# A change to a kernel

A Trainium2 kernel in raw Bass. Each change is traced through the code before it is run; then its result is given, and at the end why.

## The inputs

From the reference program:

~~~python
kernel_name = 'mk_sandwich_d1_jaxref_r4_866f90'
~~~

The reference program's inputs, by name, type and shape:

~~~text
L0_attn_hidden_states: float32 [8, 512, 512]
L0_attn_q_w: float32 [512, 512]
L0_attn_q_b: float32 [512]
L0_attn_k_w: float32 [32, 512]
L0_attn_k_b: float32 [32]
L0_attn_v_w: float32 [32, 512]
L0_attn_v_b: float32 [32]
L0_attn_o_w: float32 [512, 512]
L0_attn_o_b: float32 [512]
L0_ffn_router_weight: float32 [8, 512]
L0_ffn_gate_up_proj: float32 [8, 704, 512]
L0_ffn_down_proj: float32 [8, 512, 352]
L0_ffn_sh_gate_w: float32 [1408, 512]
L0_ffn_sh_up_w: float32 [1408, 512]
L0_ffn_sh_down_w: float32 [512, 1408]
L0_ffn_shared_gate_w: float32 [1, 512]
~~~

## The kernel

This version passes the check below. Parts that the changes do not touch are left out, as marked.

~~~python
import concourse.bass as bass
from concourse import mybir
from contextlib import ExitStack
F32 = mybir.dt.float32
F32R = mybir.dt.float32r
BF16 = mybir.dt.bfloat16
I32 = mybir.dt.int32
U32 = mybir.dt.uint32
ALU = mybir.AluOpType
ACT = mybir.ActivationFunctionType
AX_X = mybir.AxisListType.X
P = 128
S = 512
NB = 8
D = 512
C = D // P
QT = S // P
H = 16
HD = D // H
HG = P // HD
E = 8
# ... lines 22 to 27 left out
TS = 512
# ... lines 29 to 36 left out
        self.engine, self.sem, self.n = engine, sem, 0
# ... lines 38 to 41 left out
class InverseStd:
    STEPS = 4 * NEWTON + 1
# ... lines 44 to 51 left out
        self.bias = sb("bias" + name, [P, QT])
# ... lines 53 to 59 left out
    def await_stats(self, n, tiles=QT):
        self.nc.vector.wait_ge(self.row_six, QT * n + tiles)
    def aggregate(self, tiles=range(QT)):
        for i in tiles:
            last = self.nc.vector.bn_aggr(self.mean_var[:, i, :], self.stats[:, i, :])
        if tiles[-1] == QT - 1:
            last.then_inc(self.row_var, 1)
    def halve(self, n):
        self.nc.vector.wait_ge(self.row_var, 3 * n + 1)
        self.nc.vector.tensor_scalar(self.half[:], self.mean_var[:, :, 1], EPS, 0.5, ALU.add,
                                     ALU.mult).then_inc(self.row_var, 1)
    def shift_bits(self, n):
        self.nc.vector.wait_ge(self.row_var, 3 * n + 2)
        self.nc.vector.tensor_scalar(self.bits[:].bitcast(I32), self.half[:].bitcast(I32), 1, None,
                                     ALU.logical_shift_right).then_inc(self.row_var, 1)
    def guess(self, n):
        self.nc.vector.wait_ge(self.row_var, 3 * n + 3)
        self.nc.vector.tensor_scalar(self.t[:, 2, :].bitcast(I32), self.bits[:].bitcast(I32), -1.0, MAGIC,
                                     ALU.mult, ALU.add).then_inc(self.guessed, 1)
    def refine(self, n):
        zero, three_halves = self.constants[:, 0, :], self.constants[:, 1, :]
        a, b, y = self.t[:, 0, :], self.t[:, 1, :], self.t[:, 2, :]
        at = self.STEPS * n
        self.nc.gpsimd.wait_ge(self.guessed, n + 1)
        def step(out, in0, in1, op):
            nonlocal at
            at += 1
            self.nc.gpsimd.tensor_tensor(out, in0, in1, op).then_inc(self.newton, 1)
            self.nc.gpsimd.wait_ge(self.newton, at)
        for k in range(NEWTON):
            step(a, y, y, ALU.mult)
            step(b, a, self.half[:], ALU.mult)
            step(a, three_halves, b, ALU.subtract)
            y_next = self.rstd[:] if k == NEWTON - 1 else y
            step(y_next, y, a, ALU.mult)
        step(b, self.mean_var[:, :, 0], self.rstd[:], ALU.mult)
        self.nc.gpsimd.tensor_tensor(self.bias[:], zero, b, ALU.subtract).then_inc(self.ready, 1)
def build_attention(nc, x, wq, wvk, wo, wr, qb, vkb, ob, x1_out, xn_out, logits, idf, idb, mask, norm_constants):
    ctx = ExitStack()
    with ctx:
        def sb(name, shape, dt=F32):
            return ctx.enter_context(nc.sbuf_tensor("at_" + name, shape, dt))
        def sem(name):
            return ctx.enter_context(nc.semaphore("at_" + name))
        wq_s = [sb(f"wq{j}", [P, C, D], F32R) for j in range(2)]
        wvk_s = [sb(f"wvk{j}", [P, C, 2 * HD], F32R) for j in range(2)]
        wo_s = [sb(f"wo{j}", [P, C, D], F32R) for j in range(2)]
        wr_s = [sb(f"wr{j}", [P, C, R], F32R) for j in range(2)]
        qb_s = sb("qb", [P, C])
        vkb_s = sb("vkb", [2 * HD, 1])
        vks_s = sb("vks", [2 * HD, 1])
        vkbs_s = sb("vkbs", [2 * HD, 1])
        ob_s = sb("ob", [P, D])
        x_in = sb("x_in", [P, QT, D])
        x_res = sb("x_res", [P, QT, D])
        y = sb("y", [P, QT, D])
        xn2 = sb("xn2", [P, QT, D])
        xT = [sb(f"xT{j}", [P, C, S], F32R) for j in range(2)]
        vk = sb("vk", [2 * HD, S])
        vk_h = [sb(f"vk_h{j}", [2 * HD, S], F32R) for j in range(2)]
        q_h = [[sb(f"q_h{j}{r}", [P, S], F32R) for j in range(2)] for r in range(2)]
# ... lines 121 to 137 stand in the diff
        x_in_s, x_res_s = sem("x_in_s"), sem("x_res_s")
        q_moved = [sem(f"q_moved{c}") for c in range(C)]
        q_spilled = [sem(f"q_spilled{c}") for c in range(C)]
# ... lines 141 to 163 stand in the diff
            turn(0, True, False)
            with engine.Fori(1, NB - 1) as b:
                turn(b, False, False)
            turn(NB - 1, False, True)
        def seq(dram, b):
            return dram[bass.ds(b, 1)].rearrange("o p t d -> p (o t) d")
        @block.sync
        def _(sp):
            sp.dma_start(y[:], wq).then_inc(w_in, 16)
            sp.dma_start(xn2[:], wo).then_inc(w_in, 16)
            sp.dma_start(x_in[:], seq(x, 0)).then_inc(x_in_s, 16)
            sp.dma_start(x_res[:, :, 0:2 * HD], wvk).then_inc(w_in, 16)
            sp.dma_start(x_res[:, :, 2 * HD:2 * HD + R], wr).then_inc(w_in, 16)
            sp.dma_start(qb_s[:], qb).then_inc(b_in, 16)
            sp.dma_start(vkb_s[:], vkb).then_inc(b_in, 16)
            sp.dma_start(ob_s[:], ob.partition_broadcast(P)).then_inc(b_in, 16)
            def store_x1(n):
                sp.wait_ge(x1_ready, QT * n + QT)
                sp.dma_start(seq(x1_out, n), y[:]).then_inc(x1_stored, 16)
            def store_xn(n):
                sp.wait_ge(xn_ready, QT * n + QT)
                sp.dma_start(seq(xn_out, n), xn2[:]).then_inc(xn_stored, 16)
            def move_qkv(n):
                sp.wait_ge(qkv_lo, 5 * n + 1)
                for at, half in ((0, 0), (1, 0), (2, 1)):
                    sp.dma_start(Ks[HD * at:HD * at + HD, :].bitcast(F32),
                                 vk_h[half][HD:2 * HD, :].bitcast(F32)).then_inc(k_moved, 16)
                for c in range(C + 1):
                    if c < C:
                        sp.wait_ge(qkv_lo, 5 * n + 2 + c)
                        for half in range(2):
                            sp.dma_start(q_dram[half, c], q_h[c % 2][half][:].bitcast(F32)).then_inc(q_spilled[c], 16)
                    if c > 0:
                        sp.wait_ge(q_spilled[c - 1], 32 * n + 32)
                        for at, half in ((0, 0), (1, 1), (2, 0)):
                            sp.dma_start(Qs[HD * at:HD * at + HD, HG * (c - 1):HG * c, :].bitcast(F32),
                                         q_dram[half, c - 1].rearrange("(g d) t -> d g t", g=HG)
                                         ).then_inc(q_moved[c - 1], 16)
            move_qkv(0)
            sp.wait_ge(w_split, 4)
            sp.dma_start(x_res[:], seq(x, 0)).then_inc(x_res_s, 16)
            def turn(b, first, last):
                if not last:
                    sp.wait_ge(xT1_ps, C * b + C)
                    sp.dma_start(x_in[:], seq(x, b + 1)).then_inc(x_in_s, 16)
                if not first:
                    sp.wait_ge(x1_ready, QT * b)
                    sp.dma_start(x_res[:], seq(x, b)).then_inc(x_res_s, 16)
# ... lines 212 to 218 stand in the diff
            store_xn(NB - 1)
            sp.wait_ge(x1_stored, 16 * NB)
            sp.wait_ge(xn_stored, 16 * NB)
        @block.tensor
        def _(pe):
            def split_product(out, w, x_, cols, xcols):
                n = 0
                for c in range(C):
                    for i, j in PASSES:
                        last = nc.tensor.matmul(out, w[i][:, c, cols], x_[j][:, c, xcols],
                                                start=(n == 0), stop=(n == 3 * C - 1))
                        n += 1
                return last
            def transpose_x(src, c, out, done):
                for t in range(QT):
                    last = nc.tensor.transpose(out[:, t * P:(t + 1) * P], src[:, t, c * P:(c + 1) * P], idf[:])
                last.then_inc(done, 1)
            def project_qkv(n, u, start=False):
                if u == 0:
# ... lines 238 to 249 stand in the diff
                pe.wait_ge(qkv_lo, 5 * n + 1)
                for j in range(QT):
# ... lines 252 to 267 stand in the diff
                pe.wait_ge(lgT_ready, n + 1)
                for t in range(QT):
                    last = nc.tensor.matmul(S_ps[2][:, t * R:(t + 1) * R], lgT[:, t * P:(t + 1) * P],
                                            idf[0:R, 0:R], start=True, stop=True)
                last.then_inc(lg_ps, 1)
            def turn(b, first, last):
                for s in range(H + 3):
                    if s < H:
                        if s == 0:
                            pe.wait_ge(k_moved, 48 * b + 48)
                            pe.wait_ge(v_ready, b + 1)
                            if not first:
# ... lines 280 to 313 stand in the diff
                    if s == H + 1 and not last:
                        for u in (2, 3, 4):
                            project_qkv(b + 1, u)
# ... lines 317 to 340 stand in the diff
                    pe.wait_ge(OT_lo, C * b + c + 1)
                    if c == 0 and not last:
# ... lines 343 to 359 stand in the diff
            dve.wait_ge(b_in, 48)
            nc.vector.memset(vks_s[HD:2 * HD, :], SCALE)
            nc.vector.memset(vks_s[0:HD, :], 1.0).then_inc(w_split, 1)
            dve.wait_ge(w_split, 1)
            nc.vector.tensor_tensor(vkbs_s[:], vkb_s[:], vks_s[:], ALU.mult).then_inc(w_split, 1)
            def whole_norm(k, n, src, ready):
                for i in range(QT):
                    dve.wait_ge(ready, QT * n + i + 1)
                    norm[k].row_stats(src, i)
                norm[k].await_stats(n)
                norm[k].aggregate()
                norm[k].halve(n)
                norm[k].shift_bits(n)
                norm[k].guess(n)
            def low_x(n, c, ps, hi_sem, lo_sem):
                dve.wait_ge(hi_sem, C * n + c + 1)
                nc.vector.tensor_tensor(xT[1][:, c, :], ps[:], xT[0][:, c, :].bitcast(F32),
                                        ALU.subtract).then_inc(lo_sem, 1)
            def low_qkv(n, u):
                dve.wait_ge(qkv_hi, 5 * n + u + 1)
                if u == 0:
                    nc.vector.tensor_copy(vk_h[0][:], vk[:]).then_inc(halved, 1)
                    dve.wait_ge(halved, n + 2)
                    nc.vector.tensor_tensor(vk_h[1][:], vk[:], vk_h[0][:].bitcast(F32),
# ... lines 384 to 390 stand in the diff
                dve.wait_ge(v_ps, n + 1)
                nc.vector.tensor_copy(V[:], T_ps[0][:, 0:QT * HD].rearrange("p (t d) -> p t d", t=QT)).then_inc(v_ready, 1)
            dve.wait_ge(x_in_s, 16)
            for i in range(QT):
                norm[0].row_stats(x_in, i)
            norm[0].await_stats(0)
            norm[0].aggregate()
            norm[0].halve(0)
            norm[0].shift_bits(0)
            norm[0].guess(0)
            dve.wait_ge(w_in, 64)
            for src, dst in ((y[:], wq_s), (xn2[:], wo_s), (x_res[:, :, 0:2 * HD], wvk_s),
                             (x_res[:, :, 2 * HD:2 * HD + R], wr_s)):
                last = nc.vector.tensor_copy(dst[0][:], src)
            last.then_inc(halved, 1)
            dve.wait_ge(halved, 1)
            for src, dst in ((y[:], wq_s), (xn2[:], wo_s), (x_res[:, :, 0:2 * HD], wvk_s),
                             (x_res[:, :, 2 * HD:2 * HD + R], wr_s)):
# ... lines 409 to 415 stand in the diff
            def take_projection(n):
                dve.wait_ge(x1_stored, 16 * n)
                dve.wait_ge(xn_ready, QT * n)
                dve.wait_ge(projected, QT * n + QT)
                for i in range(QT):
                    last = nc.vector.tensor_tensor(y[:, i, :], O_ps[i][:], ob_s[:], ALU.add)
                    last.then_inc(y_ready, 1)
            def take_logits(n):
# ... lines 424 to 502 stand in the diff
            def normalize(dst, src, k, n, i, done):
                act.wait_ge(norm[k].ready, n + 1)
                nc.scalar.activation(dst[:, i, :], src[:, i, :], ACT.Identity, bias=norm[k].bias[:, i:i + 1],
                                     scale=norm[k].rstd[:, i:i + 1]).then_inc(done, 1)
            def high_x(n, c, ps, ps_sem, hi_sem):
                act.wait_ge(ps_sem, C * n + c + 1)
                nc.scalar.activation(xT[0][:, c, :], ps[:], ACT.Copy).then_inc(hi_sem, 1)
            def high_qkv(n, u, start=False):
                act.wait_ge(qkv_ps, 5 * n + u + 1)
                if u == 0:
                    if start:
                        act.wait_ge(w_split, 2)
                    else:
                        act.wait_ge(k_moved, 48 * n)
                    nc.scalar.activation(vk[:], S_ps[0][0:2 * HD, :], ACT.Identity, bias=vkbs_s[:],
                                         scale=vks_s[:]).then_inc(qkv_hi, 1)
                else:
                    if u > 2:
# ... lines 521 to 557 stand in the diff
                            act.wait_ge(mixed, C * b + g - 1)
# ... lines 559 to 602 stand in the diff
                normalize(y, y, 1, NB - 1, i, y_normed)
            act.wait_ge(xn_stored, 16 * NB - 16)
# ... lines 605 to 630 stand in the diff
    with ctx:
        def sb(name, shape, dt=F32):
            return ctx.enter_context(nc.sbuf_tensor("ro_" + name, shape, dt))
        def sem(name):
            return ctx.enter_context(nc.semaphore("ro_" + name))
        first_place = sb("first_place", [P, E])
        slots_before = sb("slots_before", [P, E])
# ... lines 638 to 641 left out
        before = sb("before", [P, P], BF16)
        ones = sb("ones", [P, P], BF16)
# ... lines 644 to 652 left out
        tiles = [sb(f"tiles{k}", [P, E]) for k in range(2)]
# ... lines 654 to 664 left out
        constants, shifted, exponentials = sem("constants"), sem("shifted"), sem("exponentials")
# ... lines 666 to 674 left out
        def _(pool):
# ... lines 676 to 686 left out
        def _(act):
# ... lines 688 to 691 left out
        def _(pe):
# ... lines 693 to 703 left out
        def _(dve):
            steps = Steps(dve, own)
            dve.wait_ge(constants, 2)
            scores = logits[:, :, 0:E]
# ... lines 708 to 715 left out
            for k in range(2):
                src = prob if k == 0 else t2
# ... lines 718 to 782 left out
        self.nc, self.pe, self.rows, self.xT, self.act = nc, pe, rows, xT, act
# ... lines 784 to 810 left out
    def transpose_x(self, src, c, idf):
        ps = self.gate_up_ps[1 - c // 2][c % 2]
        for t in range(QT):
            last = self.nc.tensor.transpose(ps[:, t * P:(t + 1) * P], src[:, t, c * P:(c + 1) * P], idf[:])
        last.then_inc(self.s["xT_done"], 1)
def high_x(nc, n, c, xT, gate_up_ps, s):
    nc.scalar.wait_ge(s["xT_done"], C * n + c + 1)
    nc.scalar.activation(xT[0][:, c, :], gate_up_ps[1 - c // 2][c % 2][:], ACT.Copy).then_inc(s["xT_hi"], 1)
def low_x(nc, n, c, xT, gate_up_ps, s):
    nc.vector.wait_ge(s["xT_hi"], C * n + c + 1)
    nc.vector.tensor_tensor(xT[1][:, c, :], gate_up_ps[1 - c // 2][c % 2][:], xT[0][:, c, :].bitcast(F32),
                            ALU.subtract).then_inc(s["xT_lo"], 1)
# ... lines 823 to 843 left out
def build_experts(nc, xn, gu, dn, ys, token_of_slot, tile_expert, idf):
    ctx = ExitStack()
    with ctx:
        def sb(name, shape, dt=F32):
            return ctx.enter_context(nc.sbuf_tensor("ex_" + name, shape, dt))
        def sem(name):
            return ctx.enter_context(nc.semaphore("ex_" + name))
# ... lines 851 to 857 left out
        index = [sb(f"index{r}", [P, QT], U32) for r in range(2)]
        xT = [sb(f"xT{j}", [P, C, TS], F32R) for j in range(2)]
# ... lines 860 to 862 left out
        bank = [ctx.enter_context(nc.psum_tensor(f"ex_bank{i}", [P, 512], F32)) for i in range(8)]
# ... lines 864 to 871 left out
        def piece(which, k, src, halves, j=None):
# ... lines 873 to 882 left out
        def _(sp):
# ... lines 884 to 901 left out
        def _(pool):
# ... lines 903 to 920 left out
        def _(pe):
# ... lines 922 to 960 left out
        def _(act):
# ... lines 962 to 984 left out
        def _(dve):
# ... lines 986 to 1001 left out
def build_shared(nc, xn, shg, shu, shd, ys, x1, out, gate, weight, slot, idf, norm_constants):
    ctx = ExitStack()
    with ctx:
        def sb(name, shape, dt=F32):
            return ctx.enter_context(nc.sbuf_tensor("sh_" + name, shape, dt))
        def sem(name):
            return ctx.enter_context(nc.semaphore("sh_" + name))
# ... lines 1009 to 1013 left out
        x_in = sb("x_in", [P, QT, D])
        xT = [sb(f"xT{j}", [P, C, TS], F32R) for j in range(2)]
# ... lines 1016 to 1019 left out
        index = sb("index", [P, 2, QT], U32)
        scales = sb("scales", [P, 3, QT])
        norm = InverseStd(nc, sb, sem, "", norm_constants)
        bank = [ctx.enter_context(nc.psum_tensor(f"sh_bank{i}", [P, 512], F32)) for i in range(8)]
# ... lines 1024 to 1026 left out
        x_in_s, x1_in, stored = sem("x_in_s"), sem("x1_in"), sem("stored")
# ... lines 1028 to 1039 left out
        def _(sp):
# ... lines 1041 to 1061 left out
        def _(pe):
# ... lines 1063 to 1090 left out
        def _(act):
# ... lines 1092 to 1102 left out
            def normalize(b):
                for i in range(QT):
                    act.wait_ge(norm.ready, b + 1)
                    nc.scalar.activation(f[:, i, :], f[:, i, :], ACT.Identity, bias=norm.bias[:, i:i + 1],
                                         scale=norm.rstd[:, i:i + 1]).then_inc(normed, 1)
            def turn(b, last, begun=0):
# ... lines 1109 to 1117 left out
                for i in range(QT):
                    act.wait_ge(s["out_done"], QT * b + i + 1)
                    nc.scalar.activation(f[:, i, :], out_ps[i][:], ACT.Copy,
                                         scale=scales[:, 2, i:i + 1]).then_inc(s["out_taken"], 1)
# ... lines 1122 to 1127 left out
        def _(dve):
# ... lines 1129 to 1171 left out
        def _(pool):
# ... lines 1173 to 1188 left out
def build_constants(nc, idf, idb, mask, norm_constants):
    with nc.semaphore("made") as made, nc.Block() as block:
        @block.gpsimd
        def _(pool):
# ... lines 1193 to 1204 left out
def build_layer(nc, x, wq, wvk, wo, wr, qb, vkb, ob, gu, dn, shg, shu, shd, out):
# ... lines 1206 to 1210 left out
    with ExitStack() as ctx:
        def sb(name, shape, dt=F32):
            return ctx.enter_context(nc.sbuf_tensor(name, shape, dt))
        idf, idb, mask = sb("idf", [P, P]), sb("idb", [P, P], BF16), sb("mask", [P, P], BF16)
# ... lines 1215 to 1256 left out
~~~

## The check

Each version is built for the chip and then run in the instruction-level simulator with its race detector on. The run must end, and the outputs must be finite and agree with the reference within bounds. A version can fail by a data race, a semaphore race, a deadlock, NaN or inf, wrong values, a read of memory that it has not written, or a refusal by the build. The simulator fills memory that was never written with NaN and refuses most reads of bytes that still belong to an earlier tile. The race detector takes semaphore waits and drains, with what follows from them, as order. Queue order serves between TensorE's matmuls and transposes, except in the row-tile case below; on another engine it does not order a compute instruction's write after an earlier compute instruction's read, whatever the distance. It also counts as data races, when nothing orders them, two engines on one PSUM bank and 32-partition quadrant, reads included; two matmuls from different row tiles of one tiling mode into one bank and quadrant; and two Pool instructions in which different Q7 cores both read or both write the same 16 partitions, the cores being counted from each operand's start partition. A wait on an engine's compute instruction covers its earlier compute instructions. Most reads of SBUF or PSUM bytes last written under another tensor's name are refused, padding included.

## Change 1, to the kernel above

~~~diff
--- before.py
+++ after.py
@@ -121,17 +121,21 @@
         Qs = sb("Qs", [3 * HD, H, S], F32R)
         Ks = sb("Ks", [3 * HD, S], F32R)
         V = sb("V", [P, QT, HD])
+        ones_f = sb("ones_f", [P, QT, HD])
         PW = QT * (QT + 1) // 2 * P
-        Pb = [sb(f"P{r}", [P, PW]) for r in range(3)]
+        minus_max = [sb(f"minus_max{r}", [P, QT, P], F32R) for r in range(3)]
         PT = [sb(f"PT{r}", [P, HG, PW]) for r in range(2)]
         OT = [sb(f"OT{j}", [P, C, S], F32R) for j in range(2)]
         nmax = sb("nmax", [P, 3, QT])
-        rsum = sb("rsum", [P, 3, QT])
-        rinv = sb("rinv", [P, 3, QT])
+        over_sum = sb("over_sum", [P, S])
+        mixed_f = sb("mixed_f", [P, S])
+        ones = sb("ones", [P, P], F32R)
         norm = [InverseStd(nc, sb, sem, f"_{of}", norm_constants) for of in ("x", "projection", "x1")]
         lgT = y[0:R, 0, :]
         bank = [ctx.enter_context(nc.psum_tensor(f"at_bank{i}", [P, 512], F32)) for i in range(8)]
-        S_ps, T_ps, A_ps = bank[0:4], bank[4:7], bank[7]
+        S_ps, T_ps = bank[0:3], bank[4:7]
+        sum_ps, A_ps = bank[3], bank[7]
+        X_ps = bank[0:4]
         O_ps = [bank[4], bank[5], bank[6], bank[7]]
         w_in, w_split = sem("w_in"), sem("w_split")
         b_in = sem("b_in")
@@ -141,23 +145,22 @@
         k_moved = sem("k_moved")
         q_dram = nc.dram_tensor("q_dram", (2, C, P, S), F32, kind="Internal").ap()
         x1_stored, xn_stored = sem("x1_stored"), sem("xn_stored")
-        scores, transposed, mixed, projected = sem("scores"), sem("transposed"), sem("mixed"), sem("projected")
+        scores, shifted, mixed, projected = sem("scores"), sem("shifted"), sem("mixed"), sem("projected")
         xT1_ps, qkv_ps, v_ps, xT2_ps = sem("xT1_ps"), sem("qkv_ps"), sem("v_ps"), sem("xT2_ps")
         rt_ps, lg_ps = sem("rt_ps"), sem("lg_ps")
-        halved, inverted = sem("halved"), sem("inverted")
-        max_ready, p_scaled, xT1_lo, xT2_lo, OT_lo = (sem("max_ready"), sem("p_scaled"), sem("xT1_lo"),
-                                                      sem("xT2_lo"), sem("OT_lo"))
+        halved, inverted, mixed_taken = sem("halved"), sem("inverted"), sem("mixed_taken")
+        max_ready, xT1_lo, xT2_lo, OT_lo = sem("max_ready"), sem("xT1_lo"), sem("xT2_lo"), sem("OT_lo")
         qkv_lo, v_ready, y_ready, lg_ready = sem("qkv_lo"), sem("v_ready"), sem("y_ready"), sem("lg_ready")
-        p_ready, pt_ready, xT1_hi, xT2_hi, OT_hi = (sem("p_ready"), sem("pt_ready"), sem("xT1_hi"),
-                                                    sem("xT2_hi"), sem("OT_hi"))
+        pt_ready, xT1_hi, xT2_hi, OT_hi = sem("pt_ready"), sem("xT1_hi"), sem("xT2_hi"), sem("OT_hi")
         qkv_hi, x_normed, y_normed, xn_ready, lgT_ready = (sem("qkv_hi"), sem("x_normed"), sem("y_normed"),
                                                            sem("xn_ready"), sem("lgT_ready"))
-        x1_ready = sem("x1_ready")
-        POFF = [i * (i + 1) // 2 * P for i in range(QT)]
-        TBANK = [(0, 0), (1, 0), (2, 0), (1, (QT - 1) * P)]
+        x1_ready, diagonal_ready, ones_ready = sem("x1_ready"), sem("diagonal_ready"), sem("ones_ready")
+        S_UNITS = [((2, 0), (0, (QT - 1) * P)), ((3, 0),), ((1, 0),)]
+        T_UNITS = [((0, 0),), ((1, 0), (3, (QT - 1) * P)), ((2, 0),)]
         TOFF = [0, QT * P, 2 * QT * P, (2 * QT - 1) * P]
+        TFROM = [0, QT * P, 2 * QT * P]
         TW = [QT * P, QT * P, 2 * P]
-        TFROM = [0, QT * P, 2 * QT * P]
+        UNIT_PS = [S_ps[0], S_ps[1], S_ps[2], S_ps[0], S_ps[1]]
         AV_STEP = [HG * g + HG + 2 for g in range(C)]
         block = ctx.enter_context(nc.Block())
         def turns(engine, turn):
@@ -212,7 +215,7 @@
                     store_x1(b - 1)
                     store_xn(b - 1)
                 if not last:
-                    sp.wait_ge(scores, H * QT * b + H * QT)
+                    sp.wait_ge(shifted, 3 * H * b + 3 * H)
                     move_qkv(b + 1)
             turns(sp, turn)
             store_x1(NB - 1)
@@ -238,12 +241,12 @@
                     pe.wait_ge(xT1_lo, C * n + C)
                     if start:
                         pe.wait_ge(w_split, 4)
-                if u == 4:
-                    pe.wait_ge(qkv_lo, 5 * n + 1)
+                if u >= 3:
+                    pe.wait_ge(qkv_lo, 5 * n + u - 2)
                 if u == 0:
                     last = split_product(S_ps[0][0:2 * HD, :], wvk_s, xT, slice(0, 2 * HD), slice(0, S))
                 else:
-                    last = split_product(S_ps[u % 4][:], wq_s, xT, slice((u - 1) * P, u * P), slice(0, S))
+                    last = split_product(UNIT_PS[u][:], wq_s, xT, slice((u - 1) * P, u * P), slice(0, S))
                 last.then_inc(qkv_ps, 1)
             def transpose_v(n):
                 pe.wait_ge(pt_ready, 3 * H * n)
@@ -252,16 +255,17 @@
                     last = nc.tensor.matmul(T_ps[0][:, j * HD:(j + 1) * HD], vk[0:HD, j * P:(j + 1) * P],
                                             idf[0:HD, 0:HD], start=True, stop=True)
                 last.then_inc(v_ps, 1)
+            pe.wait_ge(ones_ready, 2)
             pe.wait_ge(x_normed, QT)
             for c in range(C):
-                transpose_x(x_in, c, S_ps[c], xT1_ps)
+                transpose_x(x_in, c, X_ps[c], xT1_ps)
             for u in range(5):
                 project_qkv(0, u, True)
             transpose_v(0)
-            def transpose_xn(n):
+            def transpose_xn(n, chunks):
                 pe.wait_ge(xn_ready, QT * n + QT)
-                for c in range(C):
-                    transpose_x(xn2, c, S_ps[c], xT2_ps)
+                for c in chunks:
+                    transpose_x(xn2, c, X_ps[c], xT2_ps)
             def route(n):
                 pe.wait_ge(xT2_lo, C * n + C)
                 split_product(S_ps[0][0:R, :], wr_s, xT, slice(0, R), slice(0, S)).then_inc(rt_ps, 1)
@@ -280,34 +284,39 @@
                                 pe.wait_ge(lg_ready, b - 1)
                         if s % HG == 0:
                             pe.wait_ge(q_moved[s // HG], 48 * b + 48)
-                        for i in range(QT):
+                        for u, tiles in enumerate(S_UNITS):
                             if s > 0:
-                                pe.wait_ge(p_ready, H * QT * b + QT * (s - 1) + i + 1)
-                            n = (i + 1) * P
-                            nc.tensor.matmul(S_ps[i][:, 0:n], Qs[:, s, i * P:(i + 1) * P], Ks[:, 0:n],
-                                             start=True, stop=False)
-                            nc.tensor.matmul(S_ps[i][:, i * P:n], idb[:], mask[:],
-                                             start=False, stop=True).then_inc(scores, 1)
+                                pe.wait_ge(max_ready, 3 * H * b + 3 * (s - 1) + u + 1)
+                            for i, col in tiles:
+                                n = (i + 1) * P
+                                nc.tensor.matmul(S_ps[u][:, col:col + n], Qs[:, s, i * P:(i + 1) * P], Ks[:, 0:n],
+                                                 start=True, stop=False)
+                                lastt = nc.tensor.matmul(S_ps[u][:, col + i * P:col + n], idb[:], mask[:],
+                                                         start=False, stop=True)
+                            lastt.then_inc(scores, 1)
                     if s == H and not last:
                         pe.wait_ge(x_normed, QT * b + 2 * QT)
-                        pe.wait_ge(p_ready, H * QT * b + H * QT)
+                        pe.wait_ge(max_ready, 3 * H * b + 3 * H)
+                        pe.wait_ge(mixed_taken, C * b + C - 1)
                         for c in range(C):
-                            transpose_x(x_in, c, S_ps[c], xT1_ps)
+                            transpose_x(x_in, c, X_ps[c], xT1_ps)
                     if 2 <= s < H + 2:
                         h = s - 2
-                        pe.wait_ge(p_scaled, H * b + h + 1)
-                        for tb, tiles in ((0, (0,)), (1, (1, 3)), (2, (2,))):
+                        pe.wait_ge(diagonal_ready, H * b + h + 1)
+                        for tb, tiles in enumerate(T_UNITS):
                             if h > 0:
                                 pe.wait_ge(pt_ready, 3 * H * b + 3 * (h - 1) + tb + 1)
                             elif not first:
                                 pe.wait_ge(y_ready, QT * b)
-                            for j in tiles:
-                                for i in range(j, QT):
-                                    col = TBANK[j][1] + (i - j) * P
-                                    src = POFF[i] + j * P
-                                    lastt = nc.tensor.transpose(T_ps[tb][:, col:col + P],
-                                                                Pb[h % 3][:, src:src + P], idf[:])
-                            lastt.then_inc(transposed, 1)
+                            for j, col in tiles:
+                                n = (QT - j) * P
+                                nc.tensor.matmul(T_ps[tb][:, col:col + n], Ks[:, j * P:(j + 1) * P], Qs[:, h, j * P:S],
+                                                 start=True, stop=False)
+                                nc.tensor.matmul(T_ps[tb][:, col:col + P], mask[:], idb[:], start=False, stop=False)
+                                lastt = nc.tensor.matmul(T_ps[tb][:, col:col + n], ones[:],
+                                                         minus_max[h % 3][:, j:QT, :].rearrange("p i k -> p (i k)"),
+                                                         start=False, stop=True)
+                            lastt.then_inc(shifted, 1)
                     if s == H and not last:
                         project_qkv(b + 1, 0)
                         project_qkv(b + 1, 1)
@@ -317,24 +326,20 @@
                     if s in AV_STEP:
                         g = AV_STEP.index(s)
                         pe.wait_ge(pt_ready, 3 * H * b + 3 * HG * (g + 1))
-                        if not first:
-                            if g == 0:
-                                pe.wait_ge(y_ready, QT * b)
                         if g > 0:
-                            pe.wait_ge(OT_lo, C * b + g)
-                        for j in range(QT):
-                            for k in range(HG):
-                                lastt = nc.tensor.matmul(
-                                    A_ps[HD * k:HD * k + HD, j * P:S], V[:, j, :],
-                                    PT[g % 2][:, k, TOFF[j]:TOFF[j] + (QT - j) * P],
-                                    start=(j == 0), stop=(j == QT - 1), tile_position=(0, HD * k))
+                            pe.wait_ge(mixed_taken, C * b + g)
+                        for weights, out in ((V, A_ps), (ones_f, sum_ps)):
+                            for j in range(QT):
+                                for k in range(HG):
+                                    lastt = nc.tensor.matmul(
+                                        out[HD * k:HD * k + HD, j * P:S], weights[:, j, :],
+                                        PT[g % 2][:, k, TOFF[j]:TOFF[j] + (QT - j) * P],
+                                        start=(j == 0), stop=(j == QT - 1), tile_position=(0, HD * k))
                         lastt.then_inc(mixed, 1)
                 if not first:
                     if not last:
                         pe.wait_ge(qkv_lo, 5 * b + 10)
-                    else:
-                        pe.wait_ge(p_ready, H * QT * b + H * QT)
-                    transpose_xn(b - 1)
+                    transpose_xn(b - 1, range(C - 1))
                 if not last:
                     transpose_v(b + 1)
                 for c in range(C):
@@ -343,17 +348,18 @@
                         pe.wait_ge(v_ready, b + 2)
                     for i in range(QT):
                         if c == 0 and i == QT - 1:
-                            pe.wait_ge(OT_lo, C * b + C)
+                            pe.wait_ge(mixed_taken, C * b + C)
                         for n, (j, k) in enumerate(PASSES):
                             lastt = nc.tensor.matmul(O_ps[i][:], OT[j][:, c, i * P:(i + 1) * P], wo_s[k][:, c, :],
                                                      start=(c == 0 and n == 0), stop=(c == C - 1 and n == 2))
                         if c == C - 1:
                             lastt.then_inc(projected, 1)
                 if not first:
+                    transpose_xn(b - 1, [C - 1])
                     route(b - 1)
             turns(pe, turn)
             pe.wait_ge(lg_ready, NB - 1)
-            transpose_xn(NB - 1)
+            transpose_xn(NB - 1, range(C))
             route(NB - 1)
         @block.vector
         def _(dve):
@@ -384,7 +390,7 @@
                                             ALU.subtract).then_inc(qkv_lo, 1)
                 else:
                     r = (u - 1) % 2
-                    nc.vector.scalar_tensor_tensor(out=q_h[r][1][:], in0=S_ps[u % 4][:], scalar=qb_s[:, u - 1:u],
+                    nc.vector.scalar_tensor_tensor(out=q_h[r][1][:], in0=UNIT_PS[u][:], scalar=qb_s[:, u - 1:u],
                                                    in1=q_h[r][0][:].bitcast(F32), op0=ALU.add,
                                                    op1=ALU.subtract).then_inc(qkv_lo, 1)
             def take_v(n):
@@ -409,7 +415,7 @@
                 last = nc.vector.tensor_tensor(dst[1][:], src, dst[0][:].bitcast(F32), ALU.subtract)
             last.then_inc(w_split, 2)
             for c in range(C):
-                low_x(0, c, S_ps[c], xT1_hi, xT1_lo)
+                low_x(0, c, X_ps[c], xT1_hi, xT1_lo)
             for u in range(5):
                 low_qkv(0, u)
             take_v(0)
@@ -424,79 +430,74 @@
                 dve.wait_ge(lg_ps, n + 1)
                 nc.vector.tensor_copy(logits[:, bass.ds(QT * n, QT), :],
                                       S_ps[2][:, 0:QT * R].rearrange("p (t r) -> p t r", t=QT)).then_inc(lg_ready, 1)
+            def scale_mixed(n, g):
+                dve.wait_ge(mixed, C * n + g + 1)
+                nc.vector.reciprocal(over_sum[:], sum_ps[:]).then_inc(inverted, 1)
+                dve.wait_ge(inverted, C * n + g + 1)
+                nc.vector.tensor_tensor(mixed_f[:], A_ps[:], over_sum[:], ALU.mult).then_inc(mixed_taken, 1)
             def low_mixed(n, g):
                 dve.wait_ge(OT_hi, C * n + g + 1)
-                nc.vector.tensor_tensor(OT[1][:, g, :], A_ps[:], OT[0][:, g, :].bitcast(F32),
+                nc.vector.tensor_tensor(OT[1][:, g, :], mixed_f[:], OT[0][:, g, :].bitcast(F32),
                                         ALU.subtract).then_inc(OT_lo, 1)
-            def invert(n, h):
-                dve.wait_ge(p_ready, H * QT * n + QT * h + QT)
-                nc.vector.reciprocal(rinv[:, h % 3, :], rsum[:, h % 3, :]).then_inc(inverted, 1)
             def turn(b, first, last):
                 if not first:
                     take_projection(b - 1)
-                for s in range(H + 1):
-                    norms = []
-                    if not first:
-                        norms += [(1, b - 1, y, y_ready, 0), (2, b - 1, y, x1_ready, 8)]
-                    if not last:
-                        norms.append((0, b + 1, x_in, x_in_s, 4))
-                    if s < H:
-                        ending = [(k, n) for k, n, _, _, at in norms if s == at + QT]
-                        for i in range(QT):
-                            if i == 0:
-                                for k, n in ending:
-                                    norm[k].await_stats(n)
-                            dve.wait_ge(scores, H * QT * b + QT * s + i + 1)
-                            nc.vector.tensor_reduce(nmax[:, s % 3, i:i + 1], S_ps[i][:, 0:(i + 1) * P], AX_X,
-                                                    ALU.max, negate=True).then_inc(max_ready, 1)
-                            if i == 1 and s >= 1:
-                                invert(b, s - 1)
+                norms = []
+                if not first:
+                    norms += [(1, b - 1, y, y_ready, 0), (2, b - 1, y, x1_ready, 10)]
+                if not last:
+                    norms.append((0, b + 1, x_in, x_in_s, 4))
+                for s in range(H):
+                    ending = [(k, n) for k, n, _, _, at in norms if s == at + QT]
+                    for u, tiles in enumerate(S_UNITS):
+                        if u == 0:
                             for k, n in ending:
-                                if i == 0:
-                                    norm[k].aggregate()
-                                elif i == 1:
-                                    norm[k].halve(n)
-                                elif i == 2:
-                                    norm[k].shift_bits(n)
-                                else:
-                                    norm[k].guess(n)
-                    if s >= 1:
-                        h = s - 1
-                        if s == H:
-                            invert(b, h)
-                        dve.wait_ge(inverted, H * b + h + 1)
-                        for i in range(QT):
-                            o = POFF[i]
-                            last_ = nc.vector.tensor_scalar(Pb[h % 3][:, o:o + (i + 1) * P],
-                                                            Pb[h % 3][:, o:o + (i + 1) * P],
-                                                            rinv[:, h % 3, i:i + 1], None, ALU.mult)
-                        last_.then_inc(p_scaled, 1)
+                                norm[k].await_stats(n)
+                            if s >= 3:
+                                dve.wait_ge(diagonal_ready, H * b + s - 2)
+                            elif not first:
+                                dve.wait_ge(diagonal_ready, H * b)
+                        dve.wait_ge(scores, 3 * H * b + 3 * s + u + 1)
+                        for i, col in tiles:
+                            last_ = nc.vector.tensor_reduce(nmax[:, s % 3, i:i + 1], S_ps[u][:, col:col + (i + 1) * P],
+                                                            AX_X, ALU.max, negate=True)
+                        last_.then_inc(max_ready, 1)
+                        for k, n in ending:
+                            (norm[k].aggregate, lambda: norm[k].halve(n), lambda: norm[k].shift_bits(n))[u]()
                     for k, n, src, ready, at in norms:
                         if at <= s < at + QT:
                             i = s - at
                             dve.wait_ge(ready, 16 * n + 16 if k == 0 else QT * n + i + 1)
                             norm[k].row_stats(src, i)
-                    if s - 1 in AV_STEP[:3]:
-                        low_mixed(b, AV_STEP.index(s - 1))
+                    for k, n in ending:
+                        norm[k].guess(n)
+                    if s - 1 in AV_STEP:
+                        scale_mixed(b, AV_STEP.index(s - 1))
+                    if s - 2 in AV_STEP:
+                        low_mixed(b, AV_STEP.index(s - 2))
+                if AV_STEP[C - 2] == H - 2:
+                    low_mixed(b, C - 2)
                 if not last:
                     for c in range(C):
-                        low_x(b + 1, c, S_ps[c], xT1_hi, xT1_lo)
+                        low_x(b + 1, c, X_ps[c], xT1_hi, xT1_lo)
                     for u in range(5):
                         low_qkv(b + 1, u)
-                low_mixed(b, 3)
+                scale_mixed(b, C - 1)
+                low_mixed(b, C - 1)
                 if not first:
-                    for c in range(C):
-                        low_x(b - 1, c, S_ps[c], xT2_hi, xT2_lo)
+                    for c in range(C - 1):
+                        low_x(b - 1, c, X_ps[c], xT2_hi, xT2_lo)
                 if not last:
                     take_v(b + 1)
                 if not first:
+                    low_x(b - 1, C - 1, X_ps[C - 1], xT2_hi, xT2_lo)
                     take_logits(b - 1)
             turns(dve, turn)
             take_projection(NB - 1)
             whole_norm(1, NB - 1, y, y_ready)
             whole_norm(2, NB - 1, y, x1_ready)
             for c in range(C):
-                low_x(NB - 1, c, S_ps[c], xT2_hi, xT2_lo)
+                low_x(NB - 1, c, X_ps[c], xT2_hi, xT2_lo)
             take_logits(NB - 1)
         @block.scalar
         def _(act):
@@ -521,37 +522,26 @@
                         act.wait_ge(q_spilled[u - 3], 32 * n + 32)
                     elif not start:
                         act.wait_ge(q_spilled[u + 1], 32 * n)
-                    nc.scalar.activation(q_h[(u - 1) % 2][0][:], S_ps[u % 4][:], ACT.Identity,
+                    nc.scalar.activation(q_h[(u - 1) % 2][0][:], UNIT_PS[u][:], ACT.Identity,
                                          bias=qb_s[:, u - 1:u]).then_inc(qkv_hi, 1)
             for i in range(QT):
                 normalize(x_in, x_in, 0, 0, i, x_normed)
             for c in range(C):
-                high_x(0, c, S_ps[c], xT1_ps, xT1_hi)
+                high_x(0, c, X_ps[c], xT1_ps, xT1_hi)
             for u in range(5):
                 high_qkv(0, u, True)
             def high_mixed(n, g, start=False):
-                act.wait_ge(mixed, C * n + g + 1)
+                act.wait_ge(mixed_taken, C * n + g + 1)
                 if g == 0 and not start:
                     act.wait_ge(projected, QT * n)
-                nc.scalar.activation(OT[0][:, g, :], A_ps[:], ACT.Copy).then_inc(OT_hi, 1)
+                nc.scalar.activation(OT[0][:, g, :], mixed_f[:], ACT.Copy).then_inc(OT_hi, 1)
             def take_lgT(n):
                 act.wait_ge(rt_ps, n + 1)
                 act.wait_ge(x1_stored, 16 * n + 16)
                 nc.scalar.activation(lgT, S_ps[0][0:R, :], ACT.Copy).then_inc(lgT_ready, 1)
             def turn(b, first, last):
-                def exp(s, i):
-                    act.wait_ge(max_ready, H * QT * b + QT * s + i + 1)
-                    if i == 0:
-                        if s >= 3:
-                            act.wait_ge(transposed, 3 * H * b + 3 * (s - 2))
-                        elif not first:
-                            act.wait_ge(transposed, 3 * H * b)
-                    o = POFF[i]
-                    nc.scalar.activation(Pb[s % 3][:, o:o + (i + 1) * P], S_ps[i][:, 0:(i + 1) * P], ACT.Exp,
-                                         bias=nmax[:, s % 3, i:i + 1], scale=1.0,
-                                         accum_out=rsum[:, s % 3, i:i + 1]).then_inc(p_ready, 1)
-                def copy_pt(h, tb):
-                    act.wait_ge(transposed, 3 * H * b + 3 * h + tb + 1)
+                def exp(h, tb):
+                    act.wait_ge(shifted, 3 * H * b + 3 * h + tb + 1)
                     g = h // HG
                     if h % HG == 0 and tb == 0:
                         if g >= 2:
@@ -559,44 +549,34 @@
                         elif not first:
                             act.wait_ge(mixed, C * b)
                     nc.scalar.activation(PT[g % 2][:, h % HG, TFROM[tb]:TFROM[tb] + TW[tb]],
-                                         T_ps[tb][:, 0:TW[tb]], ACT.Copy).then_inc(pt_ready, 1)
-                for s in range(H + 2):
-                    if s < H:
-                        exp(s, 0)
-                        exp(s, 1)
-                    if s - 1 in AV_STEP[:3]:
-                        high_mixed(b, AV_STEP.index(s - 1), first)
+                                         T_ps[tb][:, 0:TW[tb]], ACT.Exp).then_inc(pt_ready, 1)
+                for s in range(2, H + 2):
+                    if s - 2 in AV_STEP:
+                        high_mixed(b, AV_STEP.index(s - 2), first)
                     if s == H and not last:
                         for c in range(C):
-                            high_x(b + 1, c, S_ps[c], xT1_ps, xT1_hi)
-                    if s >= 2:
-                        copy_pt(s - 2, 0)
-                    if s < H:
-                        exp(s, 2)
-                    if s >= 2:
-                        copy_pt(s - 2, 1)
-                    if s < H:
-                        exp(s, 3)
-                    if s >= 2:
-                        copy_pt(s - 2, 2)
+                            high_x(b + 1, c, X_ps[c], xT1_ps, xT1_hi)
+                    for tb in range(3):
+                        exp(s - 2, tb)
                     for i in (0, 1) if s % 2 == 0 else (2, 3):
-                        if s in (6, 7) and not first:
+                        if s in (8, 9) and not first:
                             normalize(y, y, 1, b - 1, i, y_normed)
-                        if s in (10, 11) and not last:
+                        if s in (12, 13) and not last:
                             normalize(x_in, x_in, 0, b + 1, i, x_normed)
-                        if s in (14, 15) and not first:
-                            act.wait_ge(xn_stored, 16 * b - 16)
-                            normalize(xn2, y, 2, b - 1, i, xn_ready)
                     if s == H and not last:
                         high_qkv(b + 1, 0)
                         high_qkv(b + 1, 1)
                 if not last:
                     for u in (2, 3, 4):
                         high_qkv(b + 1, u)
-                high_mixed(b, 3)
+                if not first:
+                    act.wait_ge(xn_stored, 16 * b - 16)
+                    for i in range(QT):
+                        normalize(xn2, y, 2, b - 1, i, xn_ready)
+                high_mixed(b, C - 1)
                 if not first:
                     for c in range(C):
-                        high_x(b - 1, c, S_ps[c], xT2_ps, xT2_hi)
+                        high_x(b - 1, c, X_ps[c], xT2_ps, xT2_hi)
                     take_lgT(b - 1)
             turns(act, turn)
             for i in range(QT):
@@ -605,26 +585,40 @@
             for i in range(QT):
                 normalize(xn2, y, 2, NB - 1, i, xn_ready)
             for c in range(C):
-                high_x(NB - 1, c, S_ps[c], xT2_ps, xT2_hi)
+                high_x(NB - 1, c, X_ps[c], xT2_ps, xT2_hi)
             take_lgT(NB - 1)
         @block.gpsimd
         def _(pool):
-            def add_residual(n):
-                norm[1].refine(n)
+            def add_residual(n, i):
                 pool.wait_ge(x_res_s, 16 * n + 16)
-                for i in range(QT):
-                    pool.wait_ge(y_normed, QT * n + i + 1)
-                    nc.gpsimd.tensor_tensor(y[:, i, :], y[:, i, :], x_res[:, i, :], ALU.add).then_inc(x1_ready, 1)
+                pool.wait_ge(y_normed, QT * n + i + 1)
+                nc.gpsimd.tensor_tensor(y[:, i, :], y[:, i, :], x_res[:, i, :], ALU.add).then_inc(x1_ready, 1)
+            nc.gpsimd.memset(ones_f[:], 1.0).then_inc(ones_ready, 1)
+            pool.wait_ge(ones_ready, 1)
+            nc.gpsimd.tensor_copy(ones[:], ones_f[:].rearrange("p t d -> p (t d)")).then_inc(ones_ready, 1)
             def turn(b, first, last):
-                if not first:
-                    add_residual(b - 1)
-                if not last:
-                    norm[0].refine(b + 1)
+                for h in range(H):
+                    pool.wait_ge(max_ready, 3 * H * b + 3 * h + 3)
+                    if h >= 3:
+                        pool.wait_ge(shifted, 3 * H * b + 3 * (h - 2))
+                    elif not first:
+                        pool.wait_ge(shifted, 3 * H * b)
+                    nc.gpsimd.tensor_tensor(minus_max[h % 3][:], idf[:].unsqueeze(1).to_broadcast([P, QT, P]),
+                                            nmax[:, h % 3, :].unsqueeze(2).to_broadcast([P, QT, P]),
+                                            ALU.mult).then_inc(diagonal_ready, 1)
+                    if h == 5 and not first:
+                        norm[1].refine(b - 1)
+                    if h == 8 and not last:
+                        norm[0].refine(b + 1)
+                    if 8 <= h < 8 + QT and not first:
+                        add_residual(b - 1, h - 8)
                 if not first:
                     norm[2].refine(b - 1)
             norm[0].refine(0)
             turns(pool, turn)
-            add_residual(NB - 1)
+            norm[1].refine(NB - 1)
+            for i in range(QT):
+                add_residual(NB - 1, i)
             norm[2].refine(NB - 1)
 def build_routing(nc, logits, gate, weight, slot, token_of_slot, tile_expert, idx_hi=None):
     ctx = ExitStack()
~~~

### Trace

1. Hunks in order.
 - Declarations: `Pb`, `rsum`, `rinv` go. `ones_f`, `minus_max` (3), `over_sum`, `mixed_f`, `ones` come. Banks become `S_ps` 0-2, `sum_ps` 3, `T_ps` 4-6, `A_ps` 7, with `X_ps` 0-3.
 - Semaphores: `shifted`, `mixed_taken`, `diagonal_ready`, `ones_ready` come; `transposed`, `p_ready`, `p_scaled` go. New tables `S_UNITS`, `T_UNITS`, `UNIT_PS`.
 - SP: the wait before `move_qkv(b + 1)` is on `shifted`.
 - PE: the `qkv_lo` wait for `u >= 3`, three score units, transposed scores by matmul, a second product into `sum_ps`, `transpose_xn` split into chunks.
 - DVE: `scale_mixed` is new, `low_mixed` reads `mixed_f`, the norms move by steps, `invert` and the scaling go.
 - ACT: `exp` from `T_ps` into `PT`; normalizing into `xn2` moves to the end of the turn.
 - Pool: ones, diagonals of `nmax`, norms 0 and 1 inside the head loop.

2. Tables. `S_UNITS` puts tile 2 at columns 0-383 and tile 0 at 384-511 of bank 0, tile 3 over all of bank 1, tile 1 over 256 columns of bank 2. `T_UNITS` puts j=0 in bank 4, j=1 at 0-383 and j=3 at 384-511 of bank 5, j=2 in bank 6. Does the second `start=True` in a bank damage the first group? The Trainium skill's PSUM page says `first_mm` clears bits, not data, and the first group has already ended. `TOFF` = 0, 512, 1024, 896 agrees with `TFROM` 0, 512, 1024. The layout holds.

3. Values. `mask[:]` as stationary against `idb` gives the mask transposed, in the diagonal block at `col:col+P`. `ones` times the diagonal of `nmax` adds minus the row maximum to every key row. Rounding of that shift divides out, since `sum_ps` sums the same exponentials. Space: 15360 bytes of `Pb` leave and about 11264 come, so it shrinks.

4. New names. `ones_f` is set by memset, `ones` copied from it after `ones_ready` 1, and PE waits for 2. `minus_max` is written by a Pool `tensor_tensor` on SBUF operands. `mixed_f` and `over_sum` are written before their reads.

5. Is `nmax` overwritten too early? At s=3, block 0, DVE waits `diagonal_ready` >= 1, which is head 0, the slot's reader. In a later block s=0 waits H*b. `minus_max`: at h=3 Pool waits `shifted` >= 3, head 0's three units. Both rings are guarded.

6. Bank 3. AV steps are 6, 10, 14, 18. At s=16 PE waits `mixed_taken` >= C*b+3 before transposing into `X_ps[3]`; `project_qkv(b+1, 0)` then waits for all `xT1_lo`, so g=3 at s=18 finds the bank free. The late `transpose_xn(b - 1, [C - 1])` follows `mixed_taken` C*b+4, waited for at `c == 0 and i == QT - 1`. Route waits for every `xT2_lo` before the next block. Ordered.

7. Banks 0-2. u=3 takes bank 0 after `qkv_lo` 5n+1, u=4 bank 1 after 5n+2, their previous users. The removed `p_ready` wait in the last block: PE has passed `pt_ready` 3*H*b+48, reached only after `diagonal_ready` for head 15 and hence all `max_ready`. The removed `y_ready` wait at g=0 is covered by the same wait at h=0 of that turn.

8. `mixed_f` on DVE: does `scale_mixed` overwrite while the earlier `low_mixed` reads? It waits `inverted` from a reciprocal issued after that read, and a wait covers the engine's earlier instructions. The ACT read is covered by `OT_hi`, waited for in `low_mixed`. Closed.

9. Norm pipeline within block 1. Norm 1 stats run at s=0..3, its guess follows s=4, Pool refines at h=5, ACT normalizes at s=8,9, Pool adds residuals at h=8..11, and norm 2 stats run at s=10..13. At s=10 DVE needs `x1_ready` of i=0, from Pool h=8, which needs `y_normed` from ACT s=8, which needs head 6 shifted in PE s=8. None needs DVE s=10, so there is no cycle here.

10. The moved `xn_ready`. Who waits for it? SP does, in `store_xn`: `sp.wait_ge(xn_ready, QT * n + QT)`. In SP's turn the order is `store_x1(b - 1)`, `store_xn(b - 1)`, then under `if not last:` the `shifted` wait and `move_qkv(b + 1)`. At b=1, `store_xn(0)` needs `xn_ready` >= 4, and only then can `move_qkv(2)` begin.

11. ACT at b=1. After its head loop it runs `for u in (2, 3, 4): high_qkv(b + 1, u)`, and only then `normalize(xn2, y, 2, b - 1, i, xn_ready)`. For u=3 the printed branch `if u > 2` waits `act.wait_ge(q_spilled[u - 3], 32 * n + 32)` with n=2: `q_spilled[0]` >= 96. Each `move_qkv` adds 32 to it (two DMAs of 16), so `move_qkv(0)` and `move_qkv(1)` bring it to 64. The other 32 come only from `move_qkv(2)`.

12. Can something break this ring? SP at `store_xn(0)` waits for ACT's four `xn_ready` increments; no printed instruction of another engine increments that semaphore. ACT at u=3 waits for SP's spill of chunk 0 of block 2, issued after `store_xn(0)` on the same in-order queue. The removed code normalized `xn2` at steps 14 and 15, ahead of `high_qkv`, which let SP through. Block 0 escapes: `if not first` skips the stores, so `move_qkv(1)` runs. Block 1 closes the cycle whatever the timing: SP -> `xn_ready` -> ACT -> `q_spilled[0]` -> SP.

13. PE and DVE then stall too: `qkv_hi` for u=3 never comes, so DVE stops in `low_qkv(2, 3)` and `qkv_lo` 5*b+10 is never reached.

14. Weighing. Buffers and banks traced clean through block 0 and into block 1. The certain fault is the wait cycle between ACT and SP in turn 1, independent of schedule. The forecast is a deadlock.

Verdict before the run: it deadlocks (chance of passing: 3 in 100).

### Result

The version deadlocked.

~~~text
DeadlockException: Deadlock detected!
simulate(): machine quiescent with 7 timeline(s) still parked — deadlock:
  Core 0: ACT waits for SP, SP waits for ACT.
  The program has branches, so an instruction said to be still to come may never run.
  Core 0: ACT is stuck at I-4097 (Activation, kernel.py:525): at_q_spilled0 (Sem125) is 64 and must be >= 96. SP I-211 (DMACopy, kernel.py:198) would add 16, but comes 7 instructions after I-194, where SP is stuck; 1 more instruction would add to it.
  Core 0: SP is stuck at I-194 (DMACopy, kernel.py:188): at_xn_ready (Sem160) is 0 and must be >= 4. ACT I-4109 (Activation, kernel.py:506) would add 1, but comes 6 instructions after I-4097, where ACT is stuck; 11 more instructions would add to it.
  Core 0: PL is stuck at I-4430 (EventSemaphore, just before kernel.py:606): at_max_ready (Sem145) is 96 and must be >= 99. DVE I-2954 (TensorReduce, kernel.py:462) adds 1 on each pass of its loop, and DVE is stuck in that loop at I-3349; 95 more instructions would add to it.
  Core 0: PE is stuck at I-8578 (FusedRegOps, just before kernel.py:237): at_qkv_lo (Sem149) is 13 and must be >= 15. DVE I-3337 (TensorTensor, kernel.py:389) adds 1 on each pass of its loop, and DVE is stuck in that loop at I-3349; 4 more instructions would add to it.
  Core 0: DVE is stuck at I-3349 (TensorScalarPtr, kernel.py:393): at_qkv_hi (Sem157) is 13 and must be >= 14. ACT I-4066 (Activation, kernel.py:518) adds 1 on each pass of its loop, and ACT is stuck in that loop at I-4097; 4 more instructions would add to it.
~~~

## Trying a fix

Steps 10 to 12 found this ring. ACT's `at_q_spilled0` at 64 of 96 is step 11's sum at n=2; SP's `at_xn_ready` at 0 of 4 is `store_xn(0)` ahead of `move_qkv(2)`. PE, DVE and Pool only trail. SP must spill before that wait.

~~~diff
--- before.py
+++ after.py
@@ -214,8 +214,9 @@
                     sp.dma_start(x_res[:], seq(x, b)).then_inc(x_res_s, 16)
                     store_x1(b - 1)
-                    store_xn(b - 1)
                 if not last:
                     sp.wait_ge(shifted, 3 * H * b + 3 * H)
                     move_qkv(b + 1)
+                if not first:
+                    store_xn(b - 1)
             turns(sp, turn)
             store_x1(NB - 1)
~~~

`move_qkv(b + 1)` now needs only `shifted` and `qkv_lo`, so ACT gets its spills and reaches `xn_ready`. ACT's wait for `xn_stored` 16 * b - 16 counts stores of earlier turns only, and `Ks` and `Qs` stay guarded by `shifted`. `store_x1` keeps its place for `take_lgT`. The risk is a fault in the later part of turn 1, which the stall kept from running; the orders traced there look closed. Chance of passing: 84 in 100.

The patched version passed the check.

The run confirms that the ring is gone and that the turns after it end cleanly; the patched version was not run on a chip. The patch cures the fault. The forecast's "now needs only `shifted` and `qkv_lo`" is false: `store_x1(b - 1)` still waits `x1_ready` ahead of the move, which itself waits `q_spilled`. Given up is storing `xn` before the move. Normalizing `xn2` before `for u in (2, 3, 4):` would, by the same reading, also let SP through; that was not run.

## Why change 1 failed

The deciding rule is in the code: each engine's stream passes its waits in program order, and no printed instruction of an engine other than ACT and SP increments the two semaphores of the ring. Before the change SP had the same order, but ACT normalized `xn2` before any `high_qkv` of the next block, so SP got through. A chip would hang too, since both waits are unsatisfiable there as well.

The trace in hindsight. The forecast before the first run was right. Steps 10 to 12 decided it and hold, and step 13's stalls of DVE and PE agree with the message.

Step 6 is incomplete. It says `project_qkv(b+1, 0)` "then waits for all `xT1_lo`, so g=3 at s=18 finds the bank free". That reason covers only a block that has a next block. In the last block no `xT1` transpose runs, and the AV step's own `pe.wait_ge(mixed_taken, C * b + g)` frees the bank. The patched version passed with these lines as they were.

To carry over. When a change moves a semaphore's producer later on one engine, list every wait on that semaphore, then see what the waiting queue issues after it and whether the producer's engine now needs any of that first, directly or through another engine.
